# A change to a kernel

A Trainium2 kernel in raw Bass. Each change is traced through the code before it is run; then its result is given, and at the end why.

## The inputs

From the reference program:

~~~python
kernel_name = 'mk_seq_preln_d1_jaxref_r4_6a69b6'
~~~

The reference program's inputs, by name, type and shape:

~~~text
L0_attn_x: float32 [2, 1024, 512]
L0_attn_w_qkv: float32 [512, 1536]
L0_attn_w_out: float32 [512, 512]
L0_attn_decay_param: float32 [16]
L0_ffn_gate_w: float32 [512, 8]
L0_ffn_w_gate: float32 [8, 512, 352]
L0_ffn_w_up: float32 [8, 512, 352]
L0_ffn_w_down: float32 [8, 352, 512]
L0_ffn_sw_gate: float32 [512, 704]
L0_ffn_sw_up: float32 [512, 704]
L0_ffn_sw_down: float32 [704, 512]
~~~

## The kernel

This version passes the check below. Parts that the changes do not touch are left out, as marked.

~~~python
from contextlib import ExitStack
import concourse.bass as bass
from concourse import mybir
P = 128
F32 = mybir.dt.float32
F32R = mybir.dt.float32r
F16 = mybir.dt.float16
BF16 = mybir.dt.bfloat16
I32 = mybir.dt.int32
U32 = mybir.dt.uint32
ALU = mybir.AluOpType
ACT = mybir.ActivationFunctionType
AX_X = mybir.AxisListType.X
LN_EPS = 1e-5
DEN_EPS = 1e-6
HID_SCALE = 2.0 ** -23
LN_SCALE = 2.0 ** 11
PICK_SCALE = 2.0 ** 15
def preln_decay_attention_moe(nc, x, w_qkv, w_out, decay, gate_w, w_gate, w_up, w_down,
                              sw_gate, sw_up, sw_down, out):
    B, S, D = x.shape
    T = B * S
    HEADS = decay.shape[0]
    DH = D // HEADS
    E, _, F = w_gate.shape
    KC = D // P
    NT = T // P
    BLK = 512
    TPB = BLK // P
    NB = T // BLK
    BPS = S // BLK
# ... lines 32 to 43 left out
    with ExitStack() as ctx:
        def sb(name, shape, dt=F32, stack=ctx):
            return stack.enter_context(nc.sbuf_tensor(name, shape, dt))
        def psum(name, shape, dt=F32, stack=ctx):
            return stack.enter_context(nc.psum_tensor(name, shape, dt))
# ... lines 49 to 63 left out
        SETS = E + 1
# ... lines 65 to 67 left out
        scale = sb("scale", [P, SETS, 3])
# ... lines 69 to 84 left out
        asb = lambda name, shape, dt=F32: sb(name, shape, dt, attn)
        wq_h = asb("wq_h", [P, KC, 3 * D], F32R)
        wq_l = asb("wq_l", [P, KC, 3 * D], F32R)
        wo_h = asb("wo_h", [P, KC, D], F32R)
        wo_l = asb("wo_l", [P, KC, D], F32R)
        head_of = asb("head_of", [P, DH])
        of_head = asb("of_head", [P, KC, P])
        dec = asb("dec", [P, KC])
        carry = asb("carry", [P, 2, KC])
        x_res = asb("x_res", [P, 2, D])
        stats = asb("stats", [P, 2, 6])
# ... lines 96 to 105 stand in the diff
        xnT_l = asb("xnT_l", [P, 2, KC, BLK], F32R)
        exp_z = asb("exp_z", [P, 2, BLK])
        relu_z = asb("relu_z", [P, 2, BLK])
        run_k = asb("run_k", [P, BLK])
        run_kv = asb("run_kv", [P, BLK])
        qk = asb("qk", [P, 2, BLK])
        whole = ExitStack()
        num = sb("num", [P, 2, KC, BLK], stack=whole)
# ... lines 114 to 119 stand in the diff
        xn2_hl = asb("xn2_hl", [P, 2, 2 * D], F16)
        xg_odd = asb("xg_odd", [P, 2 * KC, P], F16)
        last_raw = asb("last_raw", [P, DN])
        attn.close()
# ... lines 124 to 191 left out
        ring = [psum(f"ring{i}", [P, BLK], stack=pa) for i in range(RING)]
        ps_den = psum("ps_den", [P, BLK], stack=pa)
# ... lines 194 to 198 left out
        ps_y = psum("ps_y", [P, D], stack=pm)
        psum("ps_free", [P, 512], stack=pm)
        ps_u = psum("ps_u", [P, 512], stack=pm)
        ps_rt = psum("ps_rt", [P, 512], stack=pm)
# ... lines 203 to 211 stand in the diff
            gin1 g_mm u_mm silu_s hid_s turned_h hidTh_s hidT_s y_mm y_s yo0 yo1""".split()
        s = {n: sem(n) for n in names}
        block = ctx.enter_context(nc.Block())
        blocks = range(NB)
        chunks = range(KC)
# ... lines 217 to 232 left out
        pieces = [(E, m // HALVES, m % HALVES, raw, done) for m, (raw, done) in enumerate(zip(shared_raw, shared_done))]
# ... lines 234 to 257 left out
        def x_rows(t):
            return (x_res if t in (2, 3) else x_in)[:, t % 2, :]
        def x_loaded(t):
            return (s[f"xs{t % 2}"], 16) if t in (2, 3) else (s[f"xl{t % 2}"], 16 * (t // 2 + (t < 2)))
        def turned_x(t):
            return ps_den[:, :].rearrange("p (k q) -> p k q", k=KC) if t < TPB and t % 2 else turn[:, :, :]
        NORM_STEP = 1
        SPLIT_STEP = 9
        assert NT * 2 * E <= 512 and NORM_STEP + SHARED_PIECES < 2 * KC < SPLIT_STEP <= NB * KC - SHARED_PIECES
# ... lines 267 to 271 left out
        def bank(eng, freed_by, value):
# ... lines 273 to 275 left out
            release.append((s[freed_by], value))
# ... lines 277 to 282 left out
                    (w[OVER:P, (FC - 1) * D:DN], src[full:F, :])]
        def load_expert(eng, e):
            for dst, src in [(routed_raw[:, e, at:at + GU].rearrange("p (k f) -> p k f", f=F),
                              src[e].rearrange("(k p) f -> p k f", p=P))
# ... lines 287 to 292 stand in the diff
        @block.tensor
        def _(pe):
            def split_product(ps, pairs):
                steps = []
# ... lines 297 to 315 left out
            def turn_x1(t):
                pe.wait_ge(s["xn1"], t + 1)
                if t >= TPB:
                    turn_free()
                elif t >= 2:
                    pe.wait_ge(s["lo1"], t - 1)
                turned.append((s["lo1"], t + 1))
                for k in chunks:
                    ins = pe.transpose(turned_x(t)[:, k, :], xn[:, k * P:(k + 1) * P], ident[:, :])
                ins.then_inc(s["turned1"], 1)
            def gate_norms():
                pe.wait_ge(s["over_0"], 1)
                pe.wait_ge(s["gw_sq_s"], 1)
                pe.matmul(ps_gate[:, 0:KC * E], ones_h[:, :], gw_sq[:, :], start=True, stop=True).then_inc(s["gw_mm"], 1)
            def project(n, c, z):
                if n == 0 and c == 0:
                    pe.wait_ge(s["w_lo"], KC * {1: 1, 2: 2, 0: 3}[z])
                i = n * KC + c
                name, freed = {0: ("q", "q_act"), 1: ("k", "k_act"), 2: ("v", "kv_s")}[z]
                items[(n, c, name)] = len(release)
                ps = bank(pe, freed, i + 1)
                pairs = []
                for k in chunks:
                    cols = slice(z * D + c * P, z * D + (c + 1) * P)
                    pairs.append(((wq_h[:, k, cols], wq_l[:, k, cols]), (xnT_h[:, n % 2, k, :], xnT_l[:, n % 2, k, :])))
                split_product(ps[:, :], pairs).then_inc(s[name + "_mm"], 1)
            def sum_heads(n, c):
                i = n * KC + c
                if i == 1:
# ... lines 345 to 351 stand in the diff
            last_banks = [(turn[:, :, :].rearrange("p k q -> p (k q)"), None), (ring[1], 1), (ring[2], 2), (ring[4], 4)]
            def last_bank(c, freed_by, value):
                ps, m = last_banks[c]
                if freed_by == "a_s":
                    if m is None:
                        turn_free()
                    else:
                        pe.wait_ge(*release[ring_use(m)])
                else:
# ... lines 361 to 367 stand in the diff
                        ps = bank(pe, "a_s", n * KC + c + 1)
                    else:
                        ps = last_bank(c, "a_s", 0)
                    rows = slice(DH * c, DH * (c + 1))
                    pe.matmul(ps[:, :], of_head[rows, c, :], den[rows, :], start=True, stop=True,
                              tile_position=(DH * c, 0)).then_inc(s["ex_mm"], 1)
            def output(n, j):
                pe.wait_ge(s["al_s"], (n + 1) * KC)
                if n == 0 and j == 0:
                    pe.wait_ge(s["w_lo"], PARTS)
                if n < NB - 1:
                    items[(n, j, "out")] = len(release)
                    ps = bank(pe, "x2_s", n * TPB + j + 1)
                else:
                    ps = last_bank(j, "x2_s", 0)
                tok = slice(j * P, (j + 1) * P)
                split_product(ps[:, :], [((at_h[:, k, tok], at_l[:, n % 2, k, tok]), (wo_h[:, k, :], wo_l[:, k, :]))
                                         for k in chunks]).then_inc(s["out_mm"], 1)
            def gate(t):
# ... lines 387 to 392 left out
                for k in chunks:
                    pe.matmul(ps_gate[:, at:at + 2 * E], xg[:, k, :], gw_hl[:, k, :], start=(k == 0), stop=False)
                for k in chunks:
# ... lines 396 to 456 left out
            K, V, Q = 1, 2, 0
            for n in blocks:
                def before(step, *args):
                    if n:
                        step(n - 1, *args)
                def logits_of(j):
                    if n >= 2:
                        gate((n - 2) * TPB + j)
# ... lines 465 to 467 left out
                def next_x(j):
                    if n + 1 < NB:
                        turn_x1((n + 1) * TPB + j)
                pe.wait_ge(s["lo1"], (n + 1) * TPB)
                project(n, 0, K)
                before(sum_heads, KC - 1)
                project(n, 0, V)
                norm_step(n * KC)
                project(n, 0, Q)
                project(n, 1, K)
                if n == 0:
                    gate_norms()
# ... lines 480 to 487 stand in the diff
                project(n, 2, V)
                logits_of(2)
                sum_heads(n, 1)
                norm_step(n * KC + 2)
                next_x(1)
                project(n, 2, Q)
                next_x(2)
                logits_of(3)
                before(output, 0)
                project(n, 3, K)
                next_x(3)
                before(output, 1)
                project(n, 3, V)
                norm_step(n * KC + 3)
                before(output, 2)
                project(n, 3, Q)
                before(output, 3)
            ring_use = lambda b: max(m for m in range(len(release)) if m % RING == b)
            before_last = (NB - 2) * TPB
            last = (NB - 1) * TPB
            sum_heads(NB - 1, KC - 1)
            pe.wait_ge(s["split_s"], SHARED_PIECES)
            pe.wait_ge(*release[ring_use(0)])
            gate_w, up_w = shared_unit(0)
            gate_product(0, 0, 0, gate_w, True)
            pe.wait_ge(*release[ring_use(3)])
# ... lines 514 to 522 stand in the diff
            output(NB - 1, 1)
            gate(before_last + 3)
            output(NB - 1, 2)
            pe.wait_ge(s["x2_s"], last + 1)
            turn_hidden(0, True)
            output(NB - 1, 3)
            pe.wait_ge(s["x2_s"], last + 2)
            down_product(0, 0, shared_down(0), True, False, True)
            gate(last)
            for u in range(1, HALVES * NT):
# ... lines 533 to 543 left out
                if u == 1:
                    gate(last + 1)
                if u == 2:
                    gate(last + 2)
                    gate(last + 3)
# ... lines 549 to 573 left out
        def _(sp):
            def load_x(t):
                if t >= TPB:
                    sp.wait_ge(s["xn1"], t - 1)
                sp.dma_start(x_rows(t), xf[t * P:(t + 1) * P, :]).then_inc(x_loaded(t)[0], 16)
            def load_res(t):
                if t >= 2:
                    sp.wait_ge(s["x2_s"], t - 1)
                else:
                    sp.wait_ge(s["xn1"], TPB)
                sp.dma_start(x_res[:, t % 2, :], xf[t * P:(t + 1) * P, :]).then_inc(s[f"xr{t % 2}"], 16)
            def store_tile(t):
                sp.wait_ge(s["x2_s"], t + 1)
                if 2 <= t + 2 < NT:
                    load_res(t + 2)
                sp.dma_start(out[t * P:(t + 1) * P, :], x2[:, t % 2, :]).then_inc(s[f"x2_out{t % 2}"], 16)
            def turn_rows(t):
                sp.wait_ge(s["xn2_s"], t + 1)
                if t == 0:
                    sp.wait_ge(s["norm_mm"], SHARED_PIECES)
                if t >= 2:
                    sp.wait_ge(s["gate_mm"], t - 1)
# ... lines 596 to 601 stand in the diff
                    sp.wait_ge(s["u_mm"], HALVES * (t - 1))
                else:
                    sp.wait_ge(s["xn1"], NT)
                sp.dma_start_transpose(xT[:, t % 2], xn2_d[t * P:(t + 1) * P, :]).then_inc(s[f"xin{t % 2}"], 16)
            def turn_gathered(r, b):
                here, free = sp.to_reg(8 * (r - b) + 16), sp.to_reg(HALVES * NT + r - 1)
                sp.wait_ge(s["tables_s"], 1)
                sp.wait_ge(s[f"gin{b}"], here)
                sp.wait_ge(s["u_mm"], free)
                sp.dma_start_transpose(xT[:, b], x_job[:, b, :]).then_inc(s[f"xin{b}"], 16)
            def load_part(m):
                if m >= FREE_PARTS + 3:
                    sp.wait_ge(s["w_lo"], m - 2)
                rows = slice((m % KC) * P, (m % KC + 1) * P)
                src = w_qkv[rows, part_cols(m)] if m < QKV_PARTS else w_out[rows, :]
                sp.dma_start(raw(m), src).then_inc(raw_in(m)[0], 16)
# ... lines 618 to 621 left out
            sp.dma_start(gw[:, :, :], gate_w.rearrange("(k p) e -> p k e", p=P)).then_inc(s["gw_in"], 16)
# ... lines 623 to 632 left out
            sp.wait_ge(s["over_0"], 1)
            for dst, src in loads:
                sp.dma_start(dst, src).then_inc(s["shared_in"], 16)
            for m in range(QKV_PARTS + 1, PARTS):
                load_part(m)
            for n in range(NB + 2):
                for j in (0, 1):
                    if n and n + 1 < NB:
                        load_x((n + 1) * TPB + j)
                if n >= 2:
# ... lines 643 to 648 stand in the diff
                    turn_rows((n - 2) * TPB + 3)
                if n + 1 < NB:
                    load_x((n + 1) * TPB + 3)
                if n == NB - 1:
                    turn_tile(0)
                    turn_tile(1)
                for j in (0, 1):
                    if 1 <= n <= NB:
                        store_tile((n - 1) * TPB + j)
                        turn_rows((n - 1) * TPB + j)
                if n == NB:
# ... lines 660 to 662 left out
            for r in range(2):
                sp.wait_ge(s[f"gin{r}"], 16)
                sp.wait_ge(s["u_mm"], HALVES * (NT - 1 + r))
                sp.dma_start_transpose(xT[:, r], x_job[:, r, :]).then_inc(s[f"xin{r}"], 16)
            with sp.Fori(1, (JOBS - 1) // 2) as i:
# ... lines 668 to 670 left out
            for q in range(2):
                sp.wait_ge(s[f"yo{q}"], 16 * ((NT + JOBS - 1 - q) // 2 + 1))
        @block.gpsimd
        def _(pool):
            step = [0]
            def const(ins):
                step[0] += 1
                ins.then_inc(s["cst_a"], 1)
                pool.wait_ge(s["cst_a"], step[0])
            def band(ap, pattern, base, mult):
                const(pool.affine_select(out=ap, in_=ap, compare_op=ALU.is_ge, fill=0.0, base=base,
                                         pattern=pattern, channel_multiplier=mult))
            const(pool.memset(ident[:, :], 0.0))
            const(pool.affine_select(out=ident[:, :], in_=ident[:, :], compare_op=ALU.not_equal, fill=1.0,
# ... lines 685 to 702 stand in the diff
                pool.dma_start(dec[g * DH:(g + 1) * DH, :], bass.AP(decay.tensor, g, [[0, DH], [P // DH, KC]]),
                               allow_slow_non_contiguous=True).then_inc(s["dec_in"], 16)
            const(pool.memset(head_of[:, :], 1.0))
            band(head_of[:, :], [[-DH, DH]], 0, 1)
            band(head_of[:, :], [[DH, DH]], DH - 1, -1)
# ... lines 708 to 711 left out
            band(of_head[:, :, :], [[DH * DH, KC], [1, P]], 0, -DH)
            band(of_head[:, :, :], [[-DH * DH, KC], [-1, P]], DH - 1, DH)
            pool.nop().then_inc(s["consts"], 1)
            for n in range(NB + 2):
# ... lines 716 to 718 left out
                if n + 1 < NB:
                    for t in range(TPB):
                        rstd_1((n + 1) * TPB + t)
                for t in (0, 1):
                    if 1 <= n <= NB:
# ... lines 724 to 733 left out
            for ap, pat, b0, mult in ((iota_e, [[1, E]], 0, 0), (iota_j, [[1, JW]], 0, 0),
                                      (iota_p, [[1, P]], 0, 0), (token_1, [[0, TOPK], [P, NT]], 1, 1),
                                      (spare, [[0, 1]], T + 1, 1)):
                const(pool.iota(ap[:], pattern=pat, base=b0, channel_multiplier=mult,
# ... lines 738 to 790 left out
        def _(act):
            def hi_x(t):
                act.wait_ge(s["turned1"], t + 1)
                if t >= 2 * TPB:
                    act.wait_ge(s["q_mm"], KC * (t // TPB - 1))
                n, j = t // TPB, t % TPB
                act.copy(xnT_h[:, n % 2, :, j * P:(j + 1) * P], turned_x(t)).then_inc(s["hi1"], 1)
            def hi_w(m):
                act.wait_ge(*raw_in(m))
                act.copy(part_of(m, wq_h, wo_h), raw(m)).then_inc(s["w_hi"], 1)
            def phi_parts(n, c, which):
                i = n * KC + c
                item = k_item if which == 0 else q_item
                act.wait_ge(s["k_mm" if which == 0 else "q_mm"], i + 1)
                if i:
                    act.wait_ge(s["phik_s" if which == 0 else "num_s"], i)
                z = ring[item(n, c) % RING]
                act.activation(exp_z[:, which, :], z[:, :], ACT.Exp)
                act.activation(relu_z[:, which, :], z[:, :], ACT.Relu)\
                    .then_inc(s["k_act" if which == 0 else "q_act"], 1)
            def hi_a(n, c):
                i = n * KC + c
                act.wait_ge(s["a_s"], i + 1)
# ... lines 814 to 820 stand in the diff
                    act.wait_ge(s[f"xg{t % 2}"], 16 * (t // 2))
                act.copy(xn2_hl[:, t % 2, 0:D], xn2[:, :]).then_inc(s["hi2_s"], 1)
            def square(m):
                x, kind, h, w, done = pieces[m]
# ... lines 825 to 834 left out
            def upper(m):
                x, kind, h, w, done = pieces[m]
# ... lines 837 to 842 left out
                act.activation(done[:, 0:n], w, ACT.Copy, scale=scale[:, x, kind:kind + 1])\
                    .then_inc(s["upper_s"], 1)
            for t in range(TPB):
                hi_x(t)
# ... lines 847 to 849 left out
            act.wait_ge(s["dec_in"], 16 * (P // DH))
            act.activation(dec[:, :], dec[:, :], ACT.Exp, scale=-1.0).then_inc(s["dec_e"], 1)
            act.wait_ge(s["gw_in"], 16)
            def hi_gate():
                act.wait_ge(s["gw_set"], 5)
                act.activation(gw_hl[:, :, 0:E], gw[:, :, :], ACT.Copy, scale=gw_scale[:, 0:1]).then_inc(s["gw_h_s"], 1)
            def gate_silu(u, by, first=False):
                act.wait_ge(s["g_mm"], u + 1)
                if not first:
                    act.wait_ge(s["hid_s"], u)
                act.activation(silu[:, :], ps_g[:, 0:F], ACT.Silu, scale=by).then_inc(s["silu_s"], 1)
            def upper_hidT(u, first=False):
                act.wait_ge(s["turned_h"], u + 1)
                act.copy(hidT[:, 0], turn_h[:, 0:FC, :]).then_inc(s["hidTh_s"], 1)
            def move_y(t, b, first=False):
# ... lines 865 to 867 left out
                act.activation(y_job[:, b, :], ps_y[:, :], ACT.Copy, scale=y_scale[:, E:E + 1])\
# ... lines 869 to 873 left out
                    square(i - NORM_STEP)
                if 0 <= i - SPLIT_STEP < SHARED_PIECES:
                    upper(i - SPLIT_STEP)
# ... lines 877 to 928 stand in the diff
                if u + 1 < HALVES * NT:
                    gate_silu(u + 1, shared_by)
                else:
                    act.wait_ge(s["tables_s"], 2)
                    gate_silu(u + 1, job_silu[:, 0:1])
# ... lines 934 to 947 left out
            def job_step(r, b, ahead=2):
                u = HALVES * NT + r
                if ahead >= 1:
                    gate_silu(u + 1, job_silu[:, bass.ds(r + 1, 1)])
# ... lines 952 to 959 left out
        def _(dve):
# ... lines 961 to 964 left out
                dve.wait_ge(s["d_route"], loc[0])
            def stats_x(t):
                b = t % 2
# ... lines 968 to 973 stand in the diff
            def norm_x(t):
                b = t % 2
                dve.wait_ge(s["var1"], t + 1)
                dve.wait_ge(s["rstd1"], t + 1)
                if t:
                    dve.wait_ge(s["turned1"], t)
                dve.tensor_scalar(xn[:, :], x_rows(t), mean_var[:, b, 0:1], rstd[:, b:b + 1],
                                  ALU.subtract, ALU.mult).then_inc(s["xn1"], 1)
            def lo_x(t):
                n, j = t // TPB, t % TPB
                at = (slice(None), n % 2, slice(None), slice(j * P, (j + 1) * P))
                dve.wait_ge(s["hi1"], t + 1)
                dve.tensor_tensor(xnT_l[at], turned_x(t), xnT_h[at].bitcast(F32), ALU.subtract)\
                    .then_inc(s["lo1"], 1)
            def lo_w(m):
# ... lines 989 to 1001 stand in the diff
                dve.wait_ge(s["phik_s"], i + 1)
                dve.wait_ge(s["v_mm"], i + 1)
                dve.tensor_tensor(run_kv[:, :], run_k[:, :], ring[v_item(n, c) % RING][:, :], ALU.mult)\
# ... lines 1005 to 1011 stand in the diff
                dve.tensor_tensor_scan(run_kv[:, :], dcol, run_kv[:, :], 0.0 if start else carry[:, 1, c:c + 1],
                                       ALU.mult, ALU.add).then_inc(s["skv_s"], 1)
            def query(n, c):
                i = n * KC + c
                dve.wait_ge(s["q_act"], i + 1)
                phi_q = relu_z[:, 1, :]
# ... lines 1018 to 1040 stand in the diff
                for c in chunks:
                    i = n * KC + c
                    dve.wait_ge(s["ex_mm"], i + 1)
                    dve.wait_ge(s["num_s"], i + 1)
                    a = num[:, n % 2, c, :]
                    dve.tensor_tensor(a, a, last_bank(c) if n == NB - 1 else ring[items[(n, c, "ex")] % RING][:, :], ALU.mult).then_inc(s["a_s"], 1)
            def lo_a(n):
                for c in chunks:
                    i = n * KC + c
                    dve.wait_ge(s["ah_s"], i + 1)
                    a = num[:, n % 2, c, :]
                    dve.tensor_tensor(at_l[:, n % 2, c, :], a, at_h[:, c, :].bitcast(F32), ALU.subtract)\
                        .then_inc(s["al_s"], 1)
            def residual(t):
                b = t % 2
                dve.wait_ge(s["out_mm"], t + 1)
                dve.wait_ge(*tile_sem("xr", t))
                if t >= 2:
                    dve.wait_ge(s[f"x2_out{b}"], 16 * (t // 2))
                    dve.wait_ge(s["norm2_s"], t - 1)
                n, j = t // TPB, t % TPB
                dve.tensor_tensor(x2[:, b, :], last_bank(j) if n == NB - 1 else ring[items[(n, j, "out")] % RING][:, :], x_res[:, b, :], ALU.add)\
                    .then_inc(s["x2_s"], 1)
                dve.wait_ge(s["x2_s"], t + 1)
# ... lines 1065 to 1078 stand in the diff
                dve.tensor_tensor(hl[:, D:2 * D], xn2[:, :], hl[:, 0:D], ALU.subtract).then_inc(s["xn2_s"], 1)
            def rest_hidT(u):
                dve.wait_ge(s["hidTh_s"], u + 1)
                dve.tensor_tensor(hidT[:, 1], turn_h[:, 0:FC, :], hidT[:, 0], ALU.subtract).then_inc(s["hidT_s"], 1)
            def hidden(u, by, first=False):
# ... lines 1084 to 1087 left out
                dve.scalar_tensor_tensor(out=hid[:, :], in0=ps_u[:, 0:F], scalar=by, in1=silu[:, :],
                                         op0=ALU.mult, op1=ALU.mult).then_inc(s["hid_s"], 1)
# ... lines 1090 to 1099 left out
            def column_max(m):
                x, kind, h, w, done = pieces[m]
# ... lines 1102 to 1104 left out
            def set_scales(x, n):
                dve.wait_ge(s["max_s"], SHARED_PIECES + 3 * (n - 1))
                big, he, sc, un = col_max[:, x, :], half_exp[:, x, :], scale[:, x, :], unscale[:, x, :]
# ... lines 1108 to 1113 left out
                set_link(dve.tensor_scalar(bits(un), bits(un), 1 << 23, None, ALU.mult))
                set_link(dve.tensor_scalar(bits(sc), bits(un), -1, (127 + 127) << 23, ALU.mult, ALU.add))
                dve.tensor_scalar(silu_scale[:, x:x + 1], un[:, 0:1], 1.0 / LN_SCALE, None, ALU.mult)
                dve.tensor_scalar(hid_scale[:, x:x + 1], sc[:, 0:1], HID_SCALE / LN_SCALE, None, ALU.mult)
                set_link(dve.tensor_scalar(y_scale[:, x:x + 1], un[:, 0:1], un[:, 1:2], 1.0 / HID_SCALE,
                                           ALU.mult, ALU.mult))
                dve.tensor_tensor(y_scale[:, x:x + 1], y_scale[:, x:x + 1], un[:, 2:3], ALU.mult)\
                    .then_inc(s["set_s"], 1)
                dve.wait_ge(s["set_s"], n)
            def split(m):
                x, kind, h, w, done = pieces[m]
                n = w.shape[1]
                dve.wait_ge(s["upper_s"], m + 1)
                dve.scalar_tensor_tensor(out=done[:, n:2 * n], in0=w, scalar=scale[:, x, kind:kind + 1],
                                         in1=done[:, 0:n], op0=ALU.mult, op1=ALU.subtract).then_inc(s["split_s"], 1)
# ... lines 1129 to 1149 left out
            dve.reciprocal(dec[:, :], dec[:, :]).then_inc(s["dec_ok"], 1)
# ... lines 1151 to 1153 left out
            dve.tensor_tensor(gw_sq[:, :], gw_flat, gw_flat, ALU.mult).then_inc(s["gw_sq_s"], 1)
            def gate_scale():
                bits = lambda ap: ap.bitcast(I32)
                steps = [0]
                def gw_link(ins):
                    steps[0] += 1
                    ins.then_inc(s["gw_set"], 1)
                    dve.wait_ge(s["gw_set"], steps[0])
                dve.wait_ge(s["gw_mm"], 1)
# ... lines 1163 to 1165 left out
                gw_link(dve.tensor_scalar(bits(gw_un[:, :]), bits(gw_un[:, :]), 1 << 23, None, ALU.mult))
                gw_link(dve.tensor_scalar(bits(gw_scale[:, :]), bits(gw_un[:, :]), -1, (127 + 127) << 23, ALU.mult, ALU.add))
                gw_link(dve.tensor_scalar(logit_un[:, :], gw_un[:, :], 1.0 / LN_SCALE, None, ALU.mult))
            def lo_gate():
                dve.wait_ge(s["gw_h_s"], 1)
                dve.scalar_tensor_tensor(out=gw_hl[:, :, E:2 * E], in0=gw[:, :, :], scalar=gw_scale[:, 0:1],
                                         in1=gw_hl[:, :, 0:E], op0=ALU.mult, op1=ALU.subtract).then_inc(s["gw_l_s"], 1)
            for n in blocks:
                def before(step, *args):
                    if n:
                        step(n - 1, *args)
                def tile_before(step, j, ago=1):
                    if n >= ago:
                        step((n - ago) * TPB + j)
                def next_x(step, j):
                    if n + 1 < NB:
                        step((n + 1) * TPB + j)
# ... lines 1183 to 1188 left out
                    if 0 <= m + 1 < SHARED_PIECES:
                        fold(m + 1)
                    if m == SHARED_PIECES - 1:
                        set_scales(E, 1)
# ... lines 1193 to 1270 stand in the diff
            wide = lambda ap: ap.unsqueeze(2).broadcast_to([P, NT, E])
            def softmax_in():
                dve.wait_ge(s["gate_mm"], NT)
                both = ps_gate[:, 0:NT * 2 * E].rearrange("p (t e) -> p t e", e=2 * E)
                dve.tensor_scalar(logits[:, :, :], both[:, :, E:2 * E], logit_un[:, 0:1], None, ALU.mult)\
# ... lines 1276 to 1278 left out
                link(dve.scalar_tensor_tensor(out=logits[:, :, :], in0=both[:, :, 0:E], scalar=logit_un[:, 0:1],
                                              in1=logits[:, :, :], op0=ALU.mult, op1=ALU.add))
                link(dve.tensor_reduce(row_a[:, :], logits[:, :, :], AX_X, ALU.max))
                dve.tensor_tensor(tab_a[:, :, :], logits[:, :, :], wide(row_a[:, :]), ALU.subtract)\
                    .then_inc(s["rt_exp_in"], 1)
            def softmax_out():
                dve.wait_ge(s["rt_exp"], 1)
                link(dve.tensor_reduce(row_a[:, :], tab_a[:, :, :], AX_X, ALU.add))
                link(dve.reciprocal(row_b[:, :], row_a[:, :]))
                link(dve.tensor_tensor(score[:, :, :], tab_a[:, :, :], wide(row_b[:, :]), ALU.mult))
# ... lines 1289 to 1296 left out
            def picks():
                dve.wait_ge(s["cst_b"], 1)
                link(dve.tensor_scalar(choice_w[:, :, :], top[:, :, 0:TOPK].rearrange("p t k -> p k t"), PICK_SCALE,
                                       None, ALU.mult))
# ... lines 1301 to 1303 left out
                dve.tensor_tensor(entry[:, :, 2], weights, entry[:, :, 1], ALU.subtract)
# ... lines 1305 to 1310 left out
            def first_slots():
# ... lines 1312 to 1315 left out
                link(dve.tensor_tensor_scan(flat(upto[:, :, :]), flat(not_first[:, :, :]), flat(count[:, :, :]), 0.0,
                                            ALU.mult, ALU.add))
# ... lines 1318 to 1367 left out
            def of_jobs(out_ap, values, done):
# ... lines 1369 to 1372 left out
                dve.wait_ge(s["tables_s"], done)
            def job_weights():
                of_jobs(job_y, y_scale, 4)
                dve.tensor_tensor(job_y[:, :], job_y[:, :], job_w[:, :], ALU.mult).then_inc(s["tables_s"], 1)
# ... lines 1377 to 1419 left out
def kernel(**inputs):
# ... lines 1421 to 1426 left out
    for name in _INS:
        a = _np.ascontiguousarray(inputs[name])
        arrays[f"in_{name}_dram"] = a
        args.append(nc.dram_tensor(f"in_{name}_dram", a.shape, _mybir.dt.from_np(a.dtype), kind="ExternalInput").ap())
    B, S, D = inputs['L0_attn_x'].shape
    args.append(nc.dram_tensor("out_dram", (B * S + 128, D), _mybir.dt.float32, kind="ExternalOutput").ap())
# ... lines 1433 to 1435 left out
~~~

## The check

Each version is built for the chip and then run in the instruction-level simulator with its race detector on. The run must end, and the outputs must be finite and agree with the reference within bounds. A version can fail by a data race, a semaphore race, a deadlock, NaN or inf, wrong values, a read of memory that it has not written, or a refusal by the build. The simulator fills memory that was never written with NaN and refuses most reads of bytes that still belong to an earlier tile.

## Change 1, to the kernel above

~~~diff
--- before.py
+++ after.py
@@ -96,10 +96,12 @@
         mean_var = asb("mean_var", [P, 2, 2])
         var_eps = asb("var_eps", [P, 2])
         rstd = asb("rstd", [P, 2])
+        shift = asb("shift", [P, 2])
         stats2 = asb("stats2", [P, 2, 6])
         mean_var2 = asb("mean_var2", [P, 2, 2])
         var_eps2 = asb("var_eps2", [P, 2])
         rstd2 = asb("rstd2", [P, 2])
+        shift2 = asb("shift2", [P, 2])
         neg_half = asb("neg_half", [P, 1])
         xn = asb("xn", [P, D])
         xnT_h = asb("xnT_h", [P, 2, KC, BLK], F32R)
@@ -114,6 +116,8 @@
         whole.close()
         at_l = asb("at_l", [P, 2, KC, BLK], F32R)
         den = asb("den", [P, BLK])
+        FOLD = P // HEADS
+        den_fold = asb("den_fold", [P, BLK // FOLD])
         at_h = asb("at_h", [P, KC, BLK], F32R)
         x2 = asb("x2", [P, 2, D])
         xn2 = asb("xn2", [P, D])
@@ -203,9 +207,9 @@
         ps_norm = psum("ps_norm", [P, 512], stack=pm)
         pm.close()
         names = """wk0 wk1 wk2 wk3 wk4 wk5 wk6 wk7 w_in0 w_in1 w_in2 w_hi w_lo consts dec_in dec_e dec_1 dec_ok gw_in
-            xl0 xl1 xs0 xs1 stat1 var1 veps1 rstd1 xn1 turned1 hi1 lo1 k_mm v_mm q_mm k_act q_act
-            phik_s kv_s sk_s skv_s carry_s phiq_s qk_s num_s den_mm den_max rden_s ex_mm a_s ah_s
-            al_s out_mm xr0 xr1 x2_s stat2 var2 veps2 rstd2_s norm2_s hi2_s xn2_s xg0 xg1 gw_sq_s gw_mm gw_set
+            xl0 xl1 xs0 xs1 stat1 var1 veps1 rstd1 shift1 xn1 turned1 hi1 lo1 k_mm v_mm q_mm k_act q_act
+            phik_s kv_s sk_s skv_s carry_s phiq_s qk_s num_s den_mm den_raw den_in den_max rden_s den_out ex_mm a_s ah_s
+            al_s out_mm xr0 xr1 x2_s stat2 var2 veps2 rstd2_s shift2_s norm2_s hi2_s xn2_s xg0 xg1 gw_sq_s gw_mm gw_set
             gw_h_s gw_l_s gate_mm logit_s x2_out0 x2_out1 xn2_out0 xn2_out1 pad_out cst_a cst_b shared_in
             over_0 w0 w1 w2 w3 w4 w5 w6 w7 square_s fold_s norm_mm max_s set_s upper_s split_s
             d_set d_route rt_exp rt_exp_in picked_s hot_s route_mm tables_s xin0 xin1 gin0
@@ -287,6 +291,8 @@
                              for at, src in ((GATE_AT, w_gate), (UP_AT, w_up))]\
                     + down_parts(routed_raw[:, e, DOWN_AT:EXPERT], w_down[e]):
                 eng.dma_start(dst, src).then_inc(s[f"w{e}"], 16)
+        head_rows = lambda c: den[DH * c:DH * c + HEADS // KC, :]
+        folded_rows = lambda c: den_fold[DH * c:DH * (c + 1), :]
         def stores_done(eng):
             for name in ("x2_out0", "x2_out1", "xn2_out0", "xn2_out1"):
                 eng.wait_ge(s[name], 8 * NT)
@@ -345,7 +351,7 @@
                     pe.wait_ge(s["consts"], 2)
                 pe.wait_ge(s["qk_s"], i + 1)
                 if n and c == 1:
-                    pe.wait_ge(s["den_max"], n)
+                    pe.wait_ge(s["den_raw"], n)
                 for cc in (c - 1, c):
                     pe.matmul(ps_den[DH * cc:DH * (cc + 1), :], head_of[:, :], qk[:, cc % 2, :],
                               start=True, stop=True, tile_position=(0, DH * cc)).then_inc(s["den_mm"], 1)
@@ -361,7 +367,7 @@
                     pe.wait_ge(s["a_s"], (NB - 1) * KC + c + 1)
                 return ps
             def expand(n):
-                pe.wait_ge(s["rden_s"], n + 1)
+                pe.wait_ge(s["den_out"], 16 * KC * (n + 1))
                 for c in chunks:
                     if n < NB - 1:
                         items[(n, c, "ex")] = len(release)
@@ -480,8 +486,8 @@
                 logits_of(0)
                 project(n, 1, V)
                 norm_step(n * KC + 1)
+                project(n, 1, Q)
                 before(expand)
-                project(n, 1, Q)
                 logits_of(1)
                 project(n, 2, K)
                 next_x(0)
@@ -514,9 +520,9 @@
             up_product(0, 0, up_w, True)
             gate(before_last)
             gate(before_last + 1)
-            expand(NB - 1)
             gate_w, up_w = shared_unit(1)
             gate_product(1, 0, 0, gate_w)
+            expand(NB - 1)
             up_product(1, 0, up_w)
             gate(before_last + 2)
             output(NB - 1, 0)
@@ -596,6 +602,10 @@
                 sp.dma_start_transpose((xg_even if t % 2 == 0 else xg_odd)[:, :, :], xn2_hl[:, t % 2, :])\
                     .then_inc(s[f"xg{t % 2}"], 16)
                 sp.dma_start(xn2_d[t * P:(t + 1) * P, :], xn2_hl[:, t % 2, :]).then_inc(s[f"xn2_out{t % 2}"], 16)
+            def spread_den(n):
+                sp.wait_ge(s["rden_s"], n + 1)
+                for c in chunks:
+                    sp.dma_start(head_rows(c), folded_rows(c)).then_inc(s["den_out"], 16)
             def turn_tile(t):
                 sp.wait_ge(*tile_sem("xn2_out", t))
                 if t >= 2:
@@ -643,6 +653,8 @@
                     store_tile((n - 2) * TPB + 2)
                     turn_rows((n - 2) * TPB + 2)
                     store_tile((n - 2) * TPB + 3)
+                if 1 <= n <= NB:
+                    spread_den(n - 1)
                 if n + 1 < NB:
                     load_x((n + 1) * TPB + 2)
                 if n >= 2:
@@ -685,18 +697,21 @@
                                      base=0, pattern=[[-1, P]], channel_multiplier=1))
             const(pool.memset(neg_half[:, :], -0.5))
             pool.nop().then_inc(s["consts"], 1)
-            def rstd_of(mv, ve, rs, gate, value, got, done, by=1.0):
+            def rstd_of(mean, mv, ve, rs, sh, gate, value, got, done, shifted, by=1.0):
                 pool.wait_ge(s[gate], value)
                 pool.tensor_scalar(ve, mv, LN_EPS, by, ALU.add, ALU.mult).then_inc(s[got], 1)
                 pool.wait_ge(s[got], value)
                 pool.tensor_tensor(rs, ve, neg_half[:, :], ALU.pow).then_inc(s[done], 1)
+                pool.wait_ge(s[done], value)
+                pool.tensor_scalar(sh, mean, rs, -1.0, ALU.mult, ALU.mult).then_inc(s[shifted], 1)
             def rstd_1(t):
                 b = t % 2
-                rstd_of(mean_var[:, b, 1:2], var_eps[:, b:b + 1], rstd[:, b:b + 1], "var1", t + 1, "veps1", "rstd1")
+                rstd_of(mean_var[:, b, 0:1], mean_var[:, b, 1:2], var_eps[:, b:b + 1], rstd[:, b:b + 1],
+                        shift[:, b:b + 1], "var1", t + 1, "veps1", "rstd1", "shift1")
             def rstd_2(t):
                 b = t % 2
-                rstd_of(mean_var2[:, b, 1:2], var_eps2[:, b:b + 1], rstd2[:, b:b + 1], "var2", t + 1, "veps2",
-                        "rstd2_s", LN_SCALE ** -2)
+                rstd_of(mean_var2[:, b, 0:1], mean_var2[:, b, 1:2], var_eps2[:, b:b + 1], rstd2[:, b:b + 1],
+                        shift2[:, b:b + 1], "var2", t + 1, "veps2", "rstd2_s", "shift2_s", LN_SCALE ** -2)
             for t in range(TPB):
                 rstd_1(t)
             for g in range(P // DH):
@@ -814,7 +829,36 @@
                 if n:
                     act.wait_ge(s["out_mm"], n * TPB)
                 act.copy(at_h[:, c, :], num[:, n % 2, c, :]).then_inc(s["ah_s"], 1)
-            def hi_2(t):
+            def norm_x(t):
+                b = t % 2
+                act.wait_ge(s["shift1"], t + 1)
+                act.wait_ge(s["turned1"], t)
+                act.activation(xn[:, :], x_rows(t), ACT.Identity, bias=shift[:, b:b + 1], scale=rstd[:, b:b + 1])\
+                    .then_inc(s["xn1"], 1)
+            def copy_den(n):
+                act.wait_ge(s["den_mm"], (n + 1) * KC)
+                if n:
+                    act.wait_ge(s["ex_mm"], n * KC)
+                act.copy(den[:, :], ps_den[:, :]).then_inc(s["den_raw"], 1)
+                act.wait_ge(s["den_raw"], n + 1)
+                if n:
+                    act.wait_ge(s["den_out"], 16 * KC * n)
+                for c in chunks:
+                    act.dma_start(folded_rows(c), head_rows(c)).then_inc(s["den_in"], 16)
+            def carry_states(n, c):
+                if (n + 1) % BPS:
+                    i = n * KC + c
+                    act.wait_ge(s["sk_s"], i + 1)
+                    act.copy(carry[:, 0, c:c + 1], run_k[:, BLK - 1:BLK])
+                    act.wait_ge(s["skv_s"], i + 1)
+                    act.copy(carry[:, 1, c:c + 1], run_kv[:, BLK - 1:BLK]).then_inc(s["carry_s"], 1)
+            def rows_2(t):
+                b = t % 2
+                act.wait_ge(s["shift2_s"], t + 1)
+                if t:
+                    act.wait_ge(s["xn2_s"], t)
+                act.activation(xn2[:, :], x2[:, b, :], ACT.Identity, bias=shift2[:, b:b + 1], scale=rstd2[:, b:b + 1])\
+                    .then_inc(s["norm2_s"], 1)
                 act.wait_ge(s["norm2_s"], t + 1)
                 if t >= 2:
                     act.wait_ge(s[f"xn2_out{t % 2}"], 16 * (t // 2))
@@ -877,52 +921,62 @@
             for n in blocks:
                 def rows_before(j, ago):
                     if n >= ago:
-                        hi_2((n - ago) * TPB + j)
+                        rows_2((n - ago) * TPB + j)
+                def next_x(step, j):
+                    if n + 1 < NB:
+                        step((n + 1) * TPB + j)
                 phi_parts(n, 0, 0)
-                rows_before(1, 2)
+                if n:
+                    copy_den(n - 1)
+                rows_before(2, 2)
                 phi_parts(n, 0, 1)
-                rows_before(2, 2)
+                carry_states(n, 0)
+                rows_before(3, 2)
                 piece_step(n * KC)
                 phi_parts(n, 1, 0)
-                rows_before(3, 2)
+                next_x(norm_x, 0)
+                phi_parts(n, 1, 1)
+                carry_states(n, 1)
                 if n:
                     for c in chunks:
                         hi_a(n - 1, c)
-                phi_parts(n, 1, 1)
                 piece_step(n * KC + 1)
                 if n == 0:
                     hi_gate()
                 phi_parts(n, 2, 0)
-                def next_x(j):
-                    if n + 1 < NB:
-                        hi_x((n + 1) * TPB + j)
-                next_x(0)
-                next_x(1)
+                next_x(hi_x, 0)
+                next_x(norm_x, 1)
+                next_x(hi_x, 1)
+                next_x(norm_x, 2)
                 phi_parts(n, 2, 1)
-                next_x(2)
+                carry_states(n, 2)
+                next_x(hi_x, 2)
+                next_x(norm_x, 3)
                 piece_step(n * KC + 2)
                 phi_parts(n, 3, 0)
-                next_x(3)
+                next_x(hi_x, 3)
                 rows_before(0, 1)
                 phi_parts(n, 3, 1)
+                carry_states(n, 3)
                 piece_step(n * KC + 3)
+                rows_before(1, 1)
             shared_by = silu_scale[:, E:E + 1]
             before_last = (NB - 2) * TPB
             last = (NB - 1) * TPB
-            hi_2(before_last + 1)
+            copy_den(NB - 1)
             gate_silu(0, shared_by, True)
-            hi_2(before_last + 2)
+            rows_2(before_last + 2)
+            gate_silu(1, shared_by)
+            rows_2(before_last + 3)
             for c in chunks:
                 hi_a(NB - 1, c)
-            hi_2(before_last + 3)
-            gate_silu(1, shared_by)
-            hi_2(last)
+            rows_2(last)
             upper_hidT(0)
-            hi_2(last + 1)
+            rows_2(last + 1)
             gate_silu(2, shared_by)
-            hi_2(last + 2)
+            rows_2(last + 2)
             upper_hidT(1)
-            hi_2(last + 3)
+            rows_2(last + 3)
             move_y(0, 0, first=True)
             for u in range(2, HALVES * NT):
                 t, half = u // 2, u % 2
@@ -968,6 +1022,7 @@
                 dve.wait_ge(*x_loaded(t))
                 if t >= 2:
                     dve.wait_ge(s["xn1"], t - 1)
+                    dve.wait_ge(s["shift1"], t - 1)
                 dve.bn_stats(stats[:, b, :], x_rows(t)).then_inc(s["stat1"], 1)
                 dve.wait_ge(s["stat1"], t + 1)
                 dve.bn_aggr(mean_var[:, b, :], stats[:, b, :]).then_inc(s["var1"], 1)
@@ -989,13 +1044,15 @@
                 dve.wait_ge(s["w_hi"], m + 1)
                 dve.tensor_tensor(part_of(m, wq_l, wo_l), raw(m), part_of(m, wq_h, wo_h).bitcast(F32), ALU.subtract)\
                     .then_inc(s["w_lo"], 1)
+            def carried(i):
+                return sum((j // KC + 1) % BPS != 0 for j in range(i))
             def states(n, c):
                 i = n * KC + c
                 dcol = dec[:, c:c + 1].broadcast_to([P, BLK])
                 if i:
                     for name in ("kv_s", "sk_s", "skv_s", "qk_s", "num_s"):
                         dve.wait_ge(s[name], i)
-                    dve.wait_ge(s["carry_s"], 2 * i)
+                    dve.wait_ge(s["carry_s"], carried(i))
                 dve.wait_ge(s["k_act"], i + 1)
                 dve.scalar_tensor_tensor(out=run_k[:, :], in0=exp_z[:, 0, :], scalar=1.0, in1=relu_z[:, 0, :],
                                          op0=ALU.min, op1=ALU.add).then_inc(s["phik_s"], 1)
@@ -1005,7 +1062,7 @@
                     .then_inc(s["kv_s"], 1)
                 start = n % BPS == 0
                 if not start:
-                    dve.wait_ge(s["carry_s"], 2 * (i - KC + 1))
+                    dve.wait_ge(s["carry_s"], carried(i - KC + 1))
                 dve.tensor_tensor_scan(run_k[:, :], dcol, run_k[:, :], 0.0 if start else carry[:, 0, c:c + 1],
                                        ALU.mult, ALU.add).then_inc(s["sk_s"], 1)
                 dve.wait_ge(s["kv_s"], i + 1)
@@ -1018,23 +1075,19 @@
                 dve.scalar_tensor_tensor(out=phi_q, in0=exp_z[:, 1, :], scalar=1.0, in1=phi_q,
                                          op0=ALU.min, op1=ALU.add).then_inc(s["phiq_s"], 1)
                 dve.wait_ge(s["sk_s"], i + 1)
-                dve.tensor_copy(carry[:, 0, c:c + 1], run_k[:, BLK - 1:BLK]).then_inc(s["carry_s"], 1)
                 dve.wait_ge(s["phiq_s"], i + 1)
                 if i >= 2:
                     dve.wait_ge(s["den_mm"], i - 1)
                 dve.tensor_tensor(qk[:, c % 2, :], phi_q, run_k[:, :], ALU.mult).then_inc(s["qk_s"], 1)
                 dve.wait_ge(s["skv_s"], i + 1)
-                dve.tensor_copy(carry[:, 1, c:c + 1], run_kv[:, BLK - 1:BLK]).then_inc(s["carry_s"], 1)
                 if n >= 2:
                     dve.wait_ge(s["out_mm"], (n - 1) * TPB)
                 dve.tensor_tensor(num[:, n % 2, c, :], phi_q, run_kv[:, :], ALU.mult).then_inc(s["num_s"], 1)
-            def denominators(n):
-                dve.wait_ge(s["den_mm"], (n + 1) * KC)
-                if n:
-                    dve.wait_ge(s["ex_mm"], n * KC)
-                dve.tensor_scalar(den[:, :], ps_den[:, :], DEN_EPS, None, ALU.max).then_inc(s["den_max"], 1)
+            def invert_den(n):
+                dve.wait_ge(s["den_in"], 16 * KC * (n + 1))
+                dve.tensor_scalar(den_fold[:, :], den_fold[:, :], DEN_EPS, None, ALU.max).then_inc(s["den_max"], 1)
                 dve.wait_ge(s["den_max"], n + 1)
-                dve.reciprocal(den[:, :], den[:, :]).then_inc(s["rden_s"], 1)
+                dve.reciprocal(den_fold[:, :], den_fold[:, :]).then_inc(s["rden_s"], 1)
             def last_bank(c):
                 return (turn[:, :, :].rearrange("p k q -> p (k q)"), ring[1][:, :], ring[2][:, :], ring[4][:, :])[c]
             def divide(n):
@@ -1065,14 +1118,6 @@
                 dve.bn_stats(stats2[:, b, :], x2[:, b, :]).then_inc(s["stat2"], 1)
                 dve.wait_ge(s["stat2"], t + 1)
                 dve.bn_aggr(mean_var2[:, b, :], stats2[:, b, :]).then_inc(s["var2"], 1)
-            def norm_2(t):
-                b = t % 2
-                dve.wait_ge(s["var2"], t + 1)
-                dve.wait_ge(s["rstd2_s"], t + 1)
-                if t:
-                    dve.wait_ge(s["xn2_s"], t)
-                dve.tensor_scalar(xn2[:, :], x2[:, b, :], mean_var2[:, b, 0:1], rstd2[:, b:b + 1],
-                                  ALU.subtract, ALU.mult).then_inc(s["norm2_s"], 1)
             def lo_2(t):
                 dve.wait_ge(s["hi2_s"], t + 1)
                 hl = xn2_hl[:, t % 2, :]
@@ -1193,78 +1238,63 @@
                 def split_step(i):
                     if 0 <= i - SPLIT_STEP < SHARED_PIECES:
                         split(i - SPLIT_STEP)
-                before(denominators)
                 states(n, 0)
-                tile_before(lo_2, 1, 2)
-                tile_before(norm_2, 2, 2)
+                tile_before(lo_2, 2, 2)
                 tile_before(residual, 3, 2)
+                before(invert_den)
                 query(n, 0)
-                tile_before(lo_2, 2, 2)
                 max_step(n * KC)
                 next_x(stats_x, 0)
                 next_x(stats_x, 1)
-                tile_before(norm_2, 3, 2)
                 states(n, 1)
+                tile_before(lo_2, 3, 2)
                 if n == 0:
                     gate_scale()
-                next_x(norm_x, 0)
-                tile_before(lo_2, 3, 2)
                 before(divide)
                 split_step(n * KC)
                 query(n, 1)
                 max_step(n * KC + 1)
+                next_x(stats_x, 2)
                 before(lo_a)
+                states(n, 2)
                 next_x(lo_x, 0)
-                next_x(norm_x, 1)
-                next_x(stats_x, 2)
-                states(n, 2)
+                next_x(stats_x, 3)
                 next_x(lo_x, 1)
-                next_x(norm_x, 2)
-                next_x(stats_x, 3)
-                next_x(lo_x, 2)
-                next_x(norm_x, 3)
                 split_step(n * KC + 1)
                 query(n, 2)
                 if n == 0:
                     lo_gate()
                 max_step(n * KC + 2)
-                next_x(lo_x, 3)
+                next_x(lo_x, 2)
                 tile_before(residual, 0)
                 states(n, 3)
-                tile_before(norm_2, 0)
+                next_x(lo_x, 3)
                 tile_before(residual, 1)
                 split_step(n * KC + 2)
                 tile_before(lo_2, 0)
                 query(n, 3)
                 max_step(n * KC + 3)
                 split_step(n * KC + 3)
-                tile_before(norm_2, 1)
                 tile_before(residual, 2)
+                tile_before(lo_2, 1)
             t = (NB - 2) * TPB
             shared_by = hid_scale[:, E:E + 1]
-            denominators(NB - 1)
-            lo_2(t + 1)
             hidden(0, shared_by, True)
-            norm_2(t + 2)
             residual(t + 3)
+            invert_den(NB - 1)
+            lo_2(t + 2)
             divide(NB - 1)
-            lo_2(t + 2)
-            norm_2(t + 3)
+            lo_2(t + 3)
             lo_a(NB - 1)
-            lo_2(t + 3)
             residual(t + 4)
-            norm_2(t + 4)
             residual(t + 5)
             lo_2(t + 4)
-            norm_2(t + 5)
             hidden(1, shared_by)
             residual(t + 6)
             rest_hidT(0)
             lo_2(t + 5)
-            norm_2(t + 6)
             residual(t + 7)
             lo_2(t + 6)
-            norm_2(t + 7)
             rest_hidT(1)
             lo_2(t + 7)
             hidden(2, shared_by)
~~~

### Trace

1. Hunks in order.
 - SBUF gains `shift`, `shift2` (8 bytes per partition each) and `den_fold` [P, BLK // FOLD].
 - Semaphores added: `shift1`, `den_raw`, `den_in`, `den_out`, `shift2_s`. Views added: `head_rows`, `folded_rows`.
 - PE: `sum_heads` waits on `den_raw`, `expand` on `den_out`; `project(n, 1, Q)` now precedes `expand`, and in the tail `gate_product(1, ...)` does.
 - SP: `spread_den`. Pool: a third instruction in `rstd_of`.
 - ACT takes over `norm_x` for later tiles, the PSUM copy `copy_den`, `carry_states` and the second norm (`rows_2`).
 - DVE loses those steps, gains `carried` and `invert_den`, and is reordered.

2. Shapes. `tile_position=(0, DH * cc)` with cc up to KC-1 and `rows = slice(DH * c, DH * (c + 1))` fit DH=32, KC=4, D=512, HEADS=16. So FOLD=8 and `den_fold` is [128, 64]. `head_rows(c)` is 4 x 512 from partition 32c; `folded_rows(c)` is 32 x 64: 2048 elements each. Both step partitions in dim 0 only. Are unequal shapes legal? The Trainium skill, in its DMA page, chooses the engine count from the two sides' slowest dims separately, so the sides may split differently (4 and 32 give k=4). Whether the builder compares shapes is not printed; this stays a small residual risk.

3. Which rows of `den` matter? `head_of` is 1 where j = p // 32, so only columns j=0..3 are nonzero: ps_den rows 32c..32c+3 hold denominators, rows 32c+4..32c+31 hold zeros. `copy_den` writes all 128 rows, and `spread_den` replaces the four. `of_head` has zeros against the other rows, so 0 x 0 is added. No NaN and no unwritten row. Four folded blocks of 32 partitions fill `den_fold` before DVE touches it.

4. Ordering of the denominator path, n=0: ACT waits `den_mm` 4, copies, waits `den_raw` 1, issues four DMAs; DVE waits `den_in` 64, clamps, waits `den_max` 1, inverts; SP waits `rden_s` 1 and issues four DMAs; PE waits `den_out` 64.
 - n=1: can the ACT copy overwrite `den` under expand(0) or the spread? `act.wait_ge(s["ex_mm"], n * KC)` needs expand(0), which itself waited for `den_out` 64.
 - `den_fold` is refilled only after `den_out` 64.
 - Four DMAs share a semaphore, but every wait is for the full cumulative count and the next batch cannot start earlier. No partial count can satisfy it.
 - PE rewriting ps_den: sum_heads(n, 1) waits `den_raw` n, after the ACT read; the c=3 pair follows on PE.

5. First norm. Tiles 0..3 appear to stay with DVE's `norm_x`; its initial calls are left out. For t=4 ACT waits `shift1` 5 and `turned1` 4. The latter needs `xn1` 4, so DVE and ACT increments of `xn1` are ordered. Stats for tile 6 wait `xn1` 5 and `shift1` 5: tile 4's x, mean, rstd and shift readers are finished before mean_var slot 0 changes. Pool's read of rs follows `pool.wait_ge(s[done], value)`. The formula x*rstd - mean*rstd equals the old one.

6. Second norm. `rows_2(t)` waits `shift2_s` t+1 and `xn2_s` t; the latter covers DVE's read of tile t-1's xn2, and the hi copy through `hi2_s`. `residual(t+2)` waits `norm2_s` t+1 and its `x2_out` count, so x2, rstd2, shift2 and mean_var2 are free. The scale 2**-22 under the power -0.5 gives 2**11, applied to both scale and shift. Identity with pointer bias and scale is legal on ScalarE, as its skill page states for scale and bias.

7. Carries. `carried(i)` counts earlier items with `(j // KC + 1) % BPS` nonzero, exactly the ACT condition, and now one increment per item. For BPS=2: items 0..3 count 4, items 4..7 none; states(1,0) waits carried(1)=1, the carry of (0,0). The next overwrite of run_k waits carried(i), so ACT has read the last column. The first copy has no increment; ScalarE's queue is strict FIFO on the skill's page and the second copy's increment follows. ACT overwrites `carry` only after sk_s/skv_s i+1, after the scan reads it.

8. Deadlock, middle block n.
 - PE: k0, sum_heads(n-1,3), v0, q0, k1, gate 0, v1, q1, expand, gate 1, k2. If RING is 5, ex3 reuses v1's bank, freed by states1, which DVE runs before `divide`; k2 reuses q1's bank, freed by phi q1.
 - ACT: k0, copy_den, rows_2 of tile 2, q0, carry 0, rows_2 of tile 3, k1, norm 0, q1, carry 1, hi_a.
 - DVE: states0, lo_2(2), residual(3), invert_den, query0, stats 0 and 1, states1, lo_2(3), divide, query1, stats 2, lo_a, states2.
 - v1's bank may need residual(3), which DVE issues behind states0 and lo_2(2); both precede. DVE's query1 needs q1, which PE issues before expand; DVE issues divide before query1, so divide is not held by it.
 - SP reaches `spread_den` after store of tile 3; turn_rows of tile 2 before it needs gate 0, which PE runs before expand. turn_rows of tile 3, needing gate 1, comes after the spread. No cycle.
 - Later: hi_x0, norm 1, hi_x1, norm 2 precede phi q2 on ACT; lo_x0, lo_x1 precede query2 on DVE; PE transposes 0 and 1 precede q2. Norm 3 then needs stats 3, already issued. rows_2 of tile 0 needs residual 0, issued before states3.

9. Tail. PE emits gate and up for unit 0, two gates, gate unit 1, then expand. ACT runs copy_den, silu 0, rows_2(t+2), silu 1, rows_2(t+3), hi_a. DVE runs hidden(0), residual(t+3), invert_den, lo_2(t+2), divide. Silu 1 needs hidden(0) and gate unit 1, both ahead of expand. The spread on SP needs lo_2(t+2) for turn_rows, which precedes divide. rows_2(last) needs lo_2(t+3), before lo_a; output 0 needs lo_a. The n=0 block skips copy_den and rows_2.

10. Space and overlays. Growth is 16 + 256 bytes plus padding. Buffers placed after `attn.close()` may overlay shifted tensors; those lines are left out, and the total cannot be formed. at_l begins where num begins, same size, so that alias holds.

11. Weighing. No printed line produces a race or a cycle. The riskiest new access is ACT's rewrite of `den` ahead of its own `den_out` wait, closed by `act.wait_ge(s["ex_mm"], n * KC)` together with expand's `den_out` wait. What remains is the reshaping DMA at build time and unseen overlays. The forecast is a pass.

Verdict before the run: it passes the check (chance of passing: 82 in 100).

### Result

The version passed the check. It also gave the right result on a Trainium2 chip.

## Why change 1 passed

A near version failed with a data race:

~~~text
RaceCondition: Single-core race (core 0)
WRITE(mean_var) without proper synchronization with prior op READ(mean_var) which is Pool instruction #11, but this WRITE is only synchronized with Pool instructions through #10.
Prior Instruction I-4092 :  PL TensorScalarPtr wait:S[rstd1]>=1 out=[dt.float32@shift_set:[[2, 128], [1, 1]]] in=[dt.float32@mean_var_set:[[4, 128], [1, 1]], dt.float32@rstd_set:[[2, 128], [1, 1]], -1] op0=AluOpType.mult reverse0=False op1=AluOpType.mult reverse1=False apply_transpose=False is_tensor_scalar_addr=False is_scalar_tensor_tensor=False is_tensor_tensor_scan=False negate_second_output=False  update:S[shift1]++1
[cut]
~~~

From that version to this one:

~~~diff
--- before.py
+++ after.py
@@ -1023,4 +1023,5 @@
                 if t >= 2:
                     dve.wait_ge(s["xn1"], t - 1)
+                    dve.wait_ge(s["shift1"], t - 1)
                 dve.bn_stats(stats[:, b, :], x_rows(t)).then_inc(s["stat1"], 1)
                 dve.wait_ge(s["stat1"], t + 1)
~~~

The easiest place to break is `mean_var`, two slots reused every second tile. Pool gained a third instruction that reads the mean: `pool.tensor_scalar(sh, mean, rs, -1.0, ALU.mult, ALU.mult).then_inc(s[shifted], 1)`. Before the change, Pool read only the variance, in its first instruction, so `rstd1` covered that read; DVE's `norm_x` waits for `rstd1`, and `xn1` carried it on.

DVE's `norm_x` still waits only for `var1`, `rstd1` and `turned1`. So an `xn1` count that it raises for a tile says nothing of the new read of that tile's mean. ACT's `norm_x` does wait for `shift1`, so from tile 6 on `xn1` would suffice. If DVE norms tiles 0 to 3 (its first calls are left out), the rewrites that wait on its `xn1` counts are those of tiles 2 to 5. Tile 2's is exposed. Tile 4's is not: DVE issues it after `states(0, 0)`, whose `k_act` wait needs `xn1` 4 and so `rstd1` 4, which Pool raises after tile 2's shift.

The line that closes it is `dve.wait_ge(s["shift1"], t - 1)`. Without it, the near version fails: I-4092 waits `S[rstd1]>=1`, reads `mean_var` and raises `shift1`, so it is tile 0's shift. The printed part of the message does not name the writer; likely it is tile 2's `bn_aggr`, ordered with Pool only through #10 while the read is #11. The rule, from the message and the code: a slot's rewrite must be ordered after its last reader, not after an earlier instruction of that reader's engine.

The trace in hindsight. The forecast was right. Step 5 decided the matter, but only in part: it named the added wait and tested it at tile 6, where `xn1` 5 already implies `shift1` 5 through ACT's `norm_x`. At tile 2, where DVE's `norm_x` raises `xn1` without waiting for `shift1`, the wait is indispensable, and no step tried it. Step 11 ranked `den` as riskiest; that access is closed as stated.

The result settles step 2's doubt over unequal DMA shapes and step 10's over space and overlays. Step 5 rested on left-out first calls, step 7's worked case on an assumed BPS of 2, step 8 on an assumed RING of 5.

To carry over. When a helper gains a later read of a double-buffered statistic, check that the rewrite waits for that read's own semaphore or for a count that implies it, and run the first tiles separately if another engine consumes them with other waits.
